# Filler matmuls on the tensor engine during the dense adjacency build (dense_fill)

A Trainium2 kernel in raw Bass, reviewed for correctness before it was run.

## The reference

~~~python
import numpy as np
import jax
import jax.numpy as jnp
def _softmax(x, axis=-1):
    return jax.nn.softmax(x, axis=axis)
def _gelu(x):
    return jax.nn.gelu(x, approximate=True)
def _silu(x):
    return jax.nn.silu(x)
def _sigmoid(x):
    return jax.nn.sigmoid(x)
def _layernorm(x, axis=-1, eps=1e-05):
    m = jnp.mean(x, axis=axis, keepdims=True)
    v = jnp.var(x, axis=axis, keepdims=True)
    return (x - m) / jnp.sqrt(v + eps)
def _scatter_add(tgt, idx, src, axis=0):
    return tgt.at[idx].add(src)
def _segment_sum(src, seg, n):
    return jax.ops.segment_sum(src, seg, n)
kernel_name = 'mk_gnn_resnorm_d4_gnn_r32_3d9787'
def setup_inputs(seed: int=0):
    np.random.seed(seed)
    _w = jnp.asarray
    def _rec_inputs():
        import jax
        import jax.numpy as jnp
        _gk = jax.random.key(seed)
        x = -0.0005121 + 1.001 * jax.random.normal(jax.random.fold_in(_gk, 1), (3125, 32), jnp.float32)
        src = jax.random.randint(jax.random.fold_in(_gk, 2), (100000,), 0, 3125, jnp.int32)
        dst = jnp.minimum((3125 * jax.random.uniform(jax.random.fold_in(_gk, 3), (100000,)) ** 2.0).astype(jnp.int32), 99999)
        _o = jnp.argsort(dst, stable=True)
        src = src[_o]
        dst = dst[_o]
        edge_type_86 = jax.random.randint(jax.random.fold_in(_gk, 13), (100000,), 0, 86, jnp.int32)
        edge_weight = jax.random.uniform(jax.random.fold_in(_gk, 14), (100000,), jnp.float32, 0.0, 1)
        edge_weight1 = 0.000614103 + 0.999867 * jax.random.normal(jax.random.fold_in(_gk, 15), (100000, 1), jnp.float32)
        return (x, src, dst, edge_type_86, edge_weight, edge_weight1)
    x, src, dst, edge_type_86, edge_weight, edge_weight1 = _rec_inputs()
    def _L0_gnn_setup():
        import jax, jax.numpy as jnp
        import numpy as np
        N_NODES = 3125
        N_EDGES = 100000
        D_IN = 32
        N_HEADS = 4
        D_HEAD = 8
        key = jax.random.key(seed)
        k1, k2, k3, k4, k5, k6, k7 = jax.random.split(key, 7)
        scale = 1.0 / np.sqrt(D_IN)
        x = jax.random.normal(k1, (N_NODES, D_IN), dtype=jnp.float32)
        Wq = jax.random.normal(k2, (D_IN, N_HEADS * D_HEAD), dtype=jnp.float32) * scale
        Wk = jax.random.normal(k3, (D_IN, N_HEADS * D_HEAD), dtype=jnp.float32) * scale
        Wv = jax.random.normal(k4, (D_IN, N_HEADS * D_HEAD), dtype=jnp.float32) * scale
        Wo = jax.random.normal(k5, (N_HEADS * D_HEAD, D_IN), dtype=jnp.float32) * scale
        src = jax.random.randint(k6, (N_EDGES,), 0, N_NODES)
        dst = jax.random.randint(k7, (N_EDGES,), 0, N_NODES)
        edge_index = jnp.stack([src, dst], axis=0).astype(jnp.int64)
        return {'x': x, 'Wq': Wq, 'Wk': Wk, 'Wv': Wv, 'Wo': Wo, 'edge_index': edge_index}
    _L0_gnn_all = _L0_gnn_setup()
    _L0_gnn_in = {k: v for k, v in _L0_gnn_all.items() if k in ('Wq', 'Wk', 'Wv', 'Wo')}
    del _L0_gnn_all
    def _L1_gnn_setup():
        import jax, jax.numpy as jnp
        import numpy as np
        N_NODES = 50000
        N_EDGES = 25000
        INP_DIM = 32
        OUT_DIM = 32
        ATTN_DIM = 32
        NUM_RELS = 86
        NUM_BASES = 16
        GAMMA = 0.0
        key = jax.random.key(seed)
        ks = jax.random.split(key, 12)
        return {'h': jax.random.normal(ks[0], (N_NODES, INP_DIM), jnp.float32), 'weight': jax.random.normal(ks[1], (NUM_BASES, INP_DIM, OUT_DIM), jnp.float32), 'w_comp': jax.random.normal(ks[2], (NUM_RELS, NUM_BASES), jnp.float32), 'self_loop_weight': jax.random.normal(ks[3], (INP_DIM, OUT_DIM), jnp.float32), 'A1_w': jax.random.normal(ks[4], (ATTN_DIM, INP_DIM), jnp.float32), 'A1_b': jax.random.normal(ks[5], (ATTN_DIM,), jnp.float32), 'A2_w': jax.random.normal(ks[6], (ATTN_DIM, INP_DIM), jnp.float32), 'A2_b': jax.random.normal(ks[7], (ATTN_DIM,), jnp.float32), 'rel_emb': jax.random.normal(ks[8], (NUM_RELS, ATTN_DIM), jnp.float32), 'src': jax.random.randint(ks[9], (N_EDGES,), 0, N_NODES, jnp.int32), 'dst': jax.random.randint(ks[10], (N_EDGES,), 0, N_NODES, jnp.int32), 'etype': jax.random.randint(ks[11], (N_EDGES,), 0, NUM_RELS, jnp.int32)}
    _L1_gnn_all = _L1_gnn_setup()
    _L1_gnn_in = {k: v for k, v in _L1_gnn_all.items() if k in ('weight', 'w_comp', 'self_loop_weight', 'A1_w', 'A1_b', 'A2_w', 'A2_b', 'rel_emb')}
    del _L1_gnn_all
    def _L2_gnn_setup():
        import jax, jax.numpy as jnp
        import numpy as np
        N_NODES = 3125
        N_EDGES = 50000
        EMB_DIM = 32
        NUM_LAYERS = 3
        key = jax.random.key(seed)
        k_emb, k_w, k_row, k_col = jax.random.split(key, 4)
        emb = jax.random.normal(k_emb, (N_NODES, EMB_DIM), dtype=jnp.float32)
        edge_weight = jax.random.uniform(k_w, (N_EDGES,), dtype=jnp.float32)
        row = jax.random.randint(k_row, (N_EDGES,), 0, N_NODES, dtype=jnp.int32)
        col = jax.random.randint(k_col, (N_EDGES,), 0, N_NODES, dtype=jnp.int32)
        return {'emb': emb, 'edge_weight': edge_weight, 'row': row, 'col': col, 'num_layers': NUM_LAYERS}
    _L2_gnn_all = _L2_gnn_setup()
    _L2_gnn_in = {k: v for k, v in _L2_gnn_all.items() if k in ()}
    del _L2_gnn_all
    def _L3_gnn_setup():
        import jax, jax.numpy as jnp
        import numpy as np
        N = 50000
        E = 25000
        H = 8
        C = 32
        L = 3
        NEG_SLOPE = 0.2
        BN_EPS = 1e-05
        def gatv2_layer(x, Wl, bl, Wr, br, att, bias, src, dst, n):
            xl = (x @ Wl + bl).reshape(n, H, C)
            xr = (x @ Wr + br).reshape(n, H, C)
            e = jax.nn.leaky_relu(xl[src] + xr[dst], NEG_SLOPE)
            logits = jnp.einsum('ehc,hc->eh', e, att)
            m = jax.ops.segment_max(logits, dst, num_segments=n)
            m = jnp.where(jnp.isfinite(m), m, 0.0)
            p = jnp.exp(logits - jax.lax.stop_gradient(m)[dst])
            denom = jax.ops.segment_sum(p, dst, num_segments=n)
            alpha = p / (denom[dst] + 1e-16)
            out = jax.ops.segment_sum(xl[src] * alpha[:, :, None], dst, num_segments=n)
            return out.mean(axis=1) + bias
        def batchnorm_train(x, gamma, beta):
            mu = x.mean(axis=0)
            var = x.var(axis=0)
            return (x - mu) * jax.lax.rsqrt(var + BN_EPS) * gamma + beta
        key = jax.random.key(seed)
        ks = jax.random.split(key, 8)
        s = 1.0 / np.sqrt(C)
        return {'patch_embs': jax.random.normal(ks[0], (N, C), jnp.float32), 'edge_index': jax.random.randint(ks[1], (2, E), 0, N, dtype=jnp.int32), 'edge_attr': jax.random.normal(ks[2], (E, 1), jnp.float32), 'Wl': jax.random.normal(ks[3], (L, C, H * C), jnp.float32) * s, 'bl': jnp.zeros((L, H * C), jnp.float32), 'Wr': jax.random.normal(ks[4], (L, C, H * C), jnp.float32) * s, 'br': jnp.zeros((L, H * C), jnp.float32), 'att': jax.random.normal(ks[5], (L, H, C), jnp.float32) * s, 'conv_bias': jnp.zeros((L, C), jnp.float32), 'bn_gamma': jnp.ones((L, C), jnp.float32), 'bn_beta': jnp.zeros((L, C), jnp.float32)}
    _L3_gnn_all = _L3_gnn_setup()
    _L3_gnn_in = {k: v for k, v in _L3_gnn_all.items() if k in ('Wl', 'bl', 'Wr', 'br', 'att', 'conv_bias', 'bn_gamma', 'bn_beta')}
    del _L3_gnn_all
    return {'x': x, 'src': src, 'dst': dst, 'edge_type_86': edge_type_86, 'edge_weight': edge_weight, 'edge_weight1': edge_weight1, 'L0_gnn_Wq': _L0_gnn_in['Wq'], 'L0_gnn_Wk': _L0_gnn_in['Wk'], 'L0_gnn_Wv': _L0_gnn_in['Wv'], 'L0_gnn_Wo': _L0_gnn_in['Wo'], 'L1_gnn_weight': _L1_gnn_in['weight'], 'L1_gnn_w_comp': _L1_gnn_in['w_comp'], 'L1_gnn_self_loop_weight': _L1_gnn_in['self_loop_weight'], 'L1_gnn_A1_w': _L1_gnn_in['A1_w'], 'L1_gnn_A1_b': _L1_gnn_in['A1_b'], 'L1_gnn_A2_w': _L1_gnn_in['A2_w'], 'L1_gnn_A2_b': _L1_gnn_in['A2_b'], 'L1_gnn_rel_emb': _L1_gnn_in['rel_emb'], 'L3_gnn_Wl': _L3_gnn_in['Wl'], 'L3_gnn_bl': _L3_gnn_in['bl'], 'L3_gnn_Wr': _L3_gnn_in['Wr'], 'L3_gnn_br': _L3_gnn_in['br'], 'L3_gnn_att': _L3_gnn_in['att'], 'L3_gnn_conv_bias': _L3_gnn_in['conv_bias'], 'L3_gnn_bn_gamma': _L3_gnn_in['bn_gamma'], 'L3_gnn_bn_beta': _L3_gnn_in['bn_beta']}
def reference(x, src, dst, edge_type_86, edge_weight, edge_weight1, L0_gnn_Wq, L0_gnn_Wk, L0_gnn_Wv, L0_gnn_Wo, L1_gnn_weight, L1_gnn_w_comp, L1_gnn_self_loop_weight, L1_gnn_A1_w, L1_gnn_A1_b, L1_gnn_A2_w, L1_gnn_A2_b, L1_gnn_rel_emb, L3_gnn_Wl, L3_gnn_bl, L3_gnn_Wr, L3_gnn_br, L3_gnn_att, L3_gnn_conv_bias, L3_gnn_bn_gamma, L3_gnn_bn_beta):
    import jax
    import jax.numpy as jnp
    def _L0_gnn_ref(x, Wq, Wk, Wv, Wo, edge_index):
        import jax, jax.numpy as jnp
        import numpy as np
        N_NODES = 3125
        N_EDGES = 100000
        D_IN = 32
        N_HEADS = 4
        D_HEAD = 8
        N = x.shape[0]
        src, dst = (edge_index[0], edge_index[1])
        q = (x @ Wq).reshape(N, N_HEADS, D_HEAD)
        k = (x @ Wk).reshape(N, N_HEADS, D_HEAD)
        v = (x @ Wv).reshape(N, N_HEADS, D_HEAD)
        inv_sqrt_d = jnp.asarray(1.0 / np.sqrt(D_HEAD), dtype=x.dtype)
        scores = jnp.einsum('ehd,ehd->eh', q[dst], k[src]) * inv_sqrt_d
        m = jax.ops.segment_max(scores, dst, num_segments=N)
        m = jnp.where(jnp.isfinite(m), m, jnp.zeros_like(m))
        e = jnp.exp(scores - m[dst])
        denom = jax.ops.segment_sum(e, dst, num_segments=N)
        msg = jax.ops.segment_sum(e[:, :, None] * v[src], dst, num_segments=N)
        attn_out = msg / jnp.maximum(denom, 1e-16)[:, :, None]
        out = attn_out.reshape(N, N_HEADS * D_HEAD) @ Wo
        return x + out
    def _L1_gnn_ref(h, weight, w_comp, self_loop_weight, A1_w, A1_b, A2_w, A2_b, rel_emb, src, dst, etype):
        import jax, jax.numpy as jnp
        import numpy as np
        N_NODES = 50000
        N_EDGES = 25000
        INP_DIM = 32
        OUT_DIM = 32
        ATTN_DIM = 32
        NUM_RELS = 86
        NUM_BASES = 16
        GAMMA = 0.0
        E = src.shape[0]
        N = h.shape[0]
        x = h[src]
        y = h[dst]
        c = w_comp[etype]
        xb = jnp.einsum('ei,bio->ebo', x, weight)
        msg = jnp.einsum('eb,ebo->eo', c, xb)
        x_hat = x @ A1_w.T + A1_b
        y_hat = y @ A2_w.T + A2_b + rel_emb[etype]
        scale = jnp.sqrt(jnp.asarray(INP_DIM, h.dtype))
        a = jnp.tanh(jax.nn.relu(jnp.sum(x_hat * y_hat, axis=-1) / scale))
        a = jnp.where(a > GAMMA, a, jnp.zeros_like(a))
        nei = jax.ops.segment_sum(a[:, None] * msg, dst, num_segments=N)
        last_e = jax.ops.segment_max(jnp.arange(E, dtype=jnp.int32), dst, num_segments=N)
        last_e = jnp.clip(last_e, 0, E - 1)
        curr = h[src[last_e]] @ self_loop_weight
        in_deg = jax.ops.segment_sum(jnp.ones((E,), h.dtype), dst, num_segments=N)
        h_new = jnp.where((in_deg > 0)[:, None], nei + curr, jnp.zeros_like(nei))
        return jax.nn.relu(h_new)
    def _L2_gnn_ref(emb, edge_weight, row, col, num_layers):
        import jax, jax.numpy as jnp
        import numpy as np
        N_NODES = 3125
        N_EDGES = 50000
        EMB_DIM = 32
        NUM_LAYERS = 3
        n = emb.shape[0]
        w = edge_weight[:, None]
        X = emb
        for _ in range(num_layers):
            msgs = w * X[col]
            X = jax.ops.segment_sum(msgs, row, num_segments=n)
        return X
    def _L3_gnn_ref(patch_embs, edge_index, edge_attr, Wl, bl, Wr, br, att, conv_bias, bn_gamma, bn_beta):
        import jax, jax.numpy as jnp
        import numpy as np
        N = 50000
        E = 25000
        H = 8
        C = 32
        L = 3
        NEG_SLOPE = 0.2
        BN_EPS = 1e-05
        def gatv2_layer(x, Wl, bl, Wr, br, att, bias, src, dst, n):
            xl = (x @ Wl + bl).reshape(n, H, C)
            xr = (x @ Wr + br).reshape(n, H, C)
            e = jax.nn.leaky_relu(xl[src] + xr[dst], NEG_SLOPE)
            logits = jnp.einsum('ehc,hc->eh', e, att)
            m = jax.ops.segment_max(logits, dst, num_segments=n)
            m = jnp.where(jnp.isfinite(m), m, 0.0)
            p = jnp.exp(logits - jax.lax.stop_gradient(m)[dst])
            denom = jax.ops.segment_sum(p, dst, num_segments=n)
            alpha = p / (denom[dst] + 1e-16)
            out = jax.ops.segment_sum(xl[src] * alpha[:, :, None], dst, num_segments=n)
            return out.mean(axis=1) + bias
        def batchnorm_train(x, gamma, beta):
            mu = x.mean(axis=0)
            var = x.var(axis=0)
            return (x - mu) * jax.lax.rsqrt(var + BN_EPS) * gamma + beta
        n = patch_embs.shape[0]
        loops = jnp.arange(n, dtype=edge_index.dtype)
        src = jnp.concatenate([edge_index[0], loops])
        dst = jnp.concatenate([edge_index[1], loops])
        x = patch_embs
        h1 = gatv2_layer(x, Wl[0], bl[0], Wr[0], br[0], att[0], conv_bias[0], src, dst, n)
        x = batchnorm_train(jax.nn.leaky_relu(h1, 0.01) + x, bn_gamma[0], bn_beta[0])
        h2 = gatv2_layer(x, Wl[1], bl[1], Wr[1], br[1], att[1], conv_bias[1], src, dst, n)
        x = batchnorm_train(jax.nn.leaky_relu(h2, 0.01) + x, bn_gamma[1], bn_beta[1])
        h3 = gatv2_layer(x, Wl[2], bl[2], Wr[2], br[2], att[2], conv_bias[2], src, dst, n)
        x = batchnorm_train(h3 + x, bn_gamma[2], bn_beta[2])
        return x
    edge_index = jnp.stack([src, dst])
    x = _layernorm(x + _L0_gnn_ref(x, L0_gnn_Wq, L0_gnn_Wk, L0_gnn_Wv, L0_gnn_Wo, edge_index), axis=-1)
    x = _layernorm(x + _L1_gnn_ref(x, L1_gnn_weight, L1_gnn_w_comp, L1_gnn_self_loop_weight, L1_gnn_A1_w, L1_gnn_A1_b, L1_gnn_A2_w, L1_gnn_A2_b, L1_gnn_rel_emb, src, dst, edge_type_86), axis=-1)
    x = _layernorm(x + _L2_gnn_ref(x, edge_weight, src, dst, 3), axis=-1)
    x = _layernorm(x + _L3_gnn_ref(x, edge_index, edge_weight1, L3_gnn_Wl, L3_gnn_bl, L3_gnn_Wr, L3_gnn_br, L3_gnn_att, L3_gnn_conv_bias, L3_gnn_bn_gamma, L3_gnn_bn_beta), axis=-1)
    return x
_drawn_inputs = setup_inputs
def setup_inputs(seed=0):
    import zlib
    import numpy as np
    out = dict(_drawn_inputs(seed))
    spreads = {'L3_gnn_bl': (0.0, 1.396),
     'L3_gnn_br': (0.0, 2.0),
     'L3_gnn_conv_bias': (0.0, 0.326),
     'L3_gnn_bn_gamma': (1.0, 0.2),
     'L3_gnn_bn_beta': (0.0, 0.1)}
    factors = {'L3_gnn_Wr': 2.698}
    for name, (base, spread) in spreads.items():
        noise = np.random.default_rng([zlib.crc32(name.encode()), seed]).standard_normal(out[name].shape)
        drawn = base * np.exp(spread * noise) if base else spread * noise
        out[name] = jnp.asarray(drawn.astype(out[name].dtype))
    for name, factor in factors.items():
        out[name] = (out[name] * factor).astype(out[name].dtype)
    return out
~~~

## The kernel before

This version passed the check below.

Parts that the change does not touch are left out, as marked.

~~~python
from contextlib import ExitStack
import concourse.bass as bass
from concourse import mybir
F32 = mybir.dt.float32
BF16 = mybir.dt.bfloat16
F16 = mybir.dt.float16
I32 = mybir.dt.int32
U32 = mybir.dt.uint32
ALU = mybir.AluOpType
ACT = mybir.ActivationFunctionType
AX = mybir.AxisListType
P = 128
D = 32
N, E = 3125, 100000
K = 4
GE = K * P
NB = -(-N // P)
NP = NB * P
TAIL = N - (NB - 1) * P
RING = 4
G = -(-((E + NB * (GE - 1)) // GE) // RING) * RING
SL = G * GE
RUN = SL // P
EP = 125
EF = E // EP
NREL, NBASE = 86, 16
WIN = 8
LOS = P // WIN
HIS = -(-N // LOS)
NWIN = 392
WP = NWIN // 4
TC, TP = 7, 112
VISITS = 1176
DENSE_AT = 5 * TC * P
TYPE_W = D + NBASE
# ... lines 36 to 40 left out
LEAK = 0.2
PE_ADDS = 1
# ... lines 43 to 45 left out
BIG = 1e30
LN_EPS = 1e-5
assert EP * EF == E and RUN * P == SL and EF == RUN - 80
assert TC * TP * P >= E and NWIN * WIN > N and VISITS >= TC * TP + NWIN - 1 and VISITS % (3 * RING) == 0
class Stage:
    def __init__(self, nc, tag):
        self.nc, self.tag, self.made = nc, tag, {}
    def __call__(self, name):
        if name not in self.made:
            self.made[name] = self.nc.alloc_semaphore(name=f"{self.tag}_{name}")
# ... lines 56 to 68 left out
def allocate(nc, ctx):
    m = Mem()
    def sb(name, shape, dt=F32):
        t = ctx.enter_context(nc.sbuf_tensor(name, shape, dt))
        return t
    m.ident = sb("ident", [P, P])
    m.ident_b = sb("ident_b", [P, P], BF16)
    m.iota_b = sb("iota_b", [P, P], BF16)
    m.iota_row = sb("iota_row", [P, P])
# ... lines 78 to 131 left out
    m.w3o = sb("w3o", [P, 3, 2, D])
    m.att3 = sb("att3", [P, 3, W3])
    m.bn = sb("bn", [P, 3, 2, D])
    m.bias3 = sb("bias3", [P, 3, D])
# ... lines 136 to 148 left out
    m.ps = ctx.enter_context(nc.psum_tensor("ps", [P, 8, 512], F32))
    m.psA = m.ps[:, 0:4, :].rearrange("p (n h) w -> p n (h w)", n=2)
    m.psT = m.ps[:, 4:6, :]
    m.psC = m.ps[:, 6:8, :]
    def dram(name, shape):
        return nc.dram_tensor(name, shape, F32, kind="Internal").ap()
# ... lines 155 to 172 left out
def constants(nc, m, a):
    with ExitStack() as ctx:
        s = Stage(nc, "const")
        block = ctx.enter_context(nc.Block())
        LOADS = []
# ... lines 178 to 190 left out
        for l in range(3):
# ... lines 192 to 194 left out
            for h in range(H3):
                LOADS.append((m.w3o[(h % 4) * D:(h % 4 + 1) * D, l, h // 4, :],
                              a["L3_gnn_Wl"][l, :, h * D:(h + 1) * D]))
            LOADS.append((m.att3[:, l, :], a["L3_gnn_att"][l].rearrange("(a h) c -> a (h c)", a=1).to_broadcast([P, W3])))
            for n, w in enumerate(("L3_gnn_bn_gamma", "L3_gnn_bn_beta")):
                LOADS.append((m.bn[:, l, n, :], a[w][l:l + 1].to_broadcast([P, D])))
# ... lines 201 to 203 left out
        def _(dve):
# ... lines 205 to 226 left out
            nc.vector.tensor_tensor(weighted, m.w3[:, :, :, 0:W3],
                                    m.att3[0:D + 1, :, :].unsqueeze(2).to_broadcast([D + 1, 3, 2, W3]), ALU.mult
                                    ).then_inc(s("weighted"), 1)
            dve.wait_ge(s("weighted"), 1)
# ... lines 231 to 248 left out
        def _(pe):
            pe.wait_ge(s("ones"), 1)
            pe.wait_ge(s("brow"), 3)
            nc.tensor.matmul(m.psC[:, 0, 0:3 * D], m.ones[0:1, :], m.brow[:, :, W3:W3 + D], start=True, stop=True
                             ).then_inc(s("spread"), 1)
        @block.gpsimd
        def _(pool):
# ... lines 256 to 262 left out
            nc.gpsimd.iota(m.iota_row[:, :], [[1, P]], base=0, channel_multiplier=0,
                           allow_small_or_imprecise_dtypes=True).then_inc(s("iota"), 1)
            pool.wait_ge(s("ident"), 1)
            pool.wait_ge(s("iota"), 1)
            nc.gpsimd.tensor_copy(m.iota_b[:, :], m.iota_row[:, :])
            nc.gpsimd.tensor_copy(m.ident_b[:, :], m.ident[:, :])
            nc.gpsimd.memset(m.src_i[:, G:G + 2 * RING, :], 0)
            nc.gpsimd.memset(m.blk_i[:, G:G + 1], 0)
        @block.sync
        def _(sp):
            sp.dma_start(edge_counts(m)[0], a["dst"][0:E].rearrange("(p f) -> p f", p=EP)).then_inc(s("dst"), 16)
            sp.wait_ge(s("xzero"), 1)
            for n, (dst, src) in enumerate(LOADS):
                sp.dma_start(dst, src, allow_slow_non_contiguous=True).then_inc(s("loads"), 16)
            sp.wait_ge(s("loads"), 16 * len(LOADS))
def cut(nc, m, a):
# ... lines 279 to 295 left out
    with ExitStack() as ctx:
        s = Stage(nc, "cut")
        block = ctx.enter_context(nc.Block())
        AT_ONCE = 11
        QUEUES = (("sp", (0, 3, 6, 9)), ("act", (1, 4, 7, 10)), ("pool", (2, 5, 8)))
# ... lines 301 to 359 left out
        def _(pool):
            nc.gpsimd.iota(g_no, [[1, G]], base=0, channel_multiplier=0, allow_small_or_imprecise_dtypes=True)
            nc.gpsimd.iota(num, [[0, 1]], base=0, channel_multiplier=1,
                           allow_small_or_imprecise_dtypes=True).then_inc(s("iota"), 1)
            loads(pool, "pool")
        @block.tensor
        def _(pe):
            nc.tensor.matmul(m.psC[0:NB, 0, 0:1], counts[:, 0:NB], m.ones[0:EP, 0:1], start=True, stop=True)
            nc.tensor.matmul(m.psC[0:NB, 0, 1:2], counts[:, 1:NB + 1], m.ones[0:EP, 0:1], start=True,
                             stop=True).then_inc(s("sums"), 1)
            pe.wait_ge(s("ng"), 1)
            nc.tensor.matmul(m.psC[0:NB, 0, 2:3], m.upper[:, :], ng, start=True, stop=True).then_inc(s("sums"), 1)
            pe.wait_ge(s("masks"), 1)
            nc.tensor.matmul(m.psC[0:1, 0, 0:G], m.ones[0:NB, 0:1], val, start=True, stop=True)
            nc.tensor.matmul(m.psC[0:1, 0, G:2 * G], m.ones[0:NB, 0:1], mask, start=True, stop=True)
            nc.tensor.matmul(m.psC[:, 1, 0:G], bcol, mask, start=True, stop=True).then_inc(s("sums"), 1)
        @block.sync
        def _(sp):
# ... lines 378 to 409 left out
def tables(nc, m, name, sources, dests, tab, side, layer=None):
# ... lines 411 to 419 left out
    with ExitStack() as ctx:
# ... lines 421 to 423 left out
        def _(pe):
# ... lines 425 to 431 left out
            for b in range(NB):
# ... lines 433 to 435 left out
                for n, (weights, read) in enumerate(((sources, "tab"), (dests, "side"))):
                    need(pe, s(read), b - 1)
                    nc.tensor.matmul(bank(b, n), m.XT[0:rows, b * P:(b + 1) * P], weights, start=True,
                                     stop=True).then_inc(s(f"made_{read}"), 1)
        @block.scalar
        def _(act):
# ... lines 442 to 543 left out
def block_of(m, dve, g):
    return dve.value_load(m.blk_i[0:1, bass.ds(g, 1)], min_val=0, max_val=NB - 1)
def add_up(nc, m, dve, g, w, ps, s, blk=None):
    if blk is None:
        blk = block_of(m, dve, g)
    dve.wait_ge(s("added"), g + 1)
    need(dve, s("acc"), g + 1)
    acc = m.big[:, 0:NB * w].rearrange("p (b w) -> p b w", b=NB)[:, bass.ds(blk, 1), :].rearrange(
        "p a w -> p (a w)")
    if len(ps.shape) == 3:
        acc = acc.rearrange("p (n w) -> p n w", n=2)
    return nc.vector.tensor_tensor(acc, acc, ps, ALU.add)
def logits(nc, m, name, heads, cols, layer):
    w = m.table_d[name].shape[1]
# ... lines 558 to 568 left out
    with ExitStack() as ctx:
# ... lines 570 to 572 left out
        def _(pool):
            gather(nc, m, s, pool, m.table_d[name], w, s("read"), True)
        @block.vector
        def _(dve):
# ... lines 577 to 597 left out
            def products(g, slot):
# ... lines 599 to 601 left out
                sums = m.psA[:, half, :].rearrange("p (k c) -> p k c", k=K)
                att, att_near = att_row.unsqueeze(1), m.att3[:, layer, :].unsqueeze(1)
                nc.vector.tensor_tensor(tiles[:, 0:apart, :], m.gx[:, slot, 0:apart, 0:cols], sums[:, 0:apart, :],
                                        ALU.add).then_inc(s("summed"), 1)
# ... lines 606 to 615 left out
            def body(i, u):
                g = i * RING + u
                need(dve, s("turned"), g)
                one_hot(nc, m, g + 3, (u + 3) % RING, True, node_no).then_inc(s("one_hot"), 1)
                if not gat:
                    need(dve, s("type_turned"), g - 1)
# ... lines 622 to 644 left out
            if gat:
                nc.vector.tensor_copy(att_row, m.att3[:, layer, :])
            nc.vector.tensor_copy(node_no, m.iota_row[:, :]).then_inc(s("rows_set"), 1)
            dve.wait_ge(s("rows_set"), 1)
            for g in range(3):
                one_hot(nc, m, g, g, True, node_no).then_inc(s("one_hot"), 1)
            groups(dve, body)
            last = G // RING - 1
# ... lines 653 to 686 left out
        def _(pe):
            def turn(g, slot):
                pe.wait_ge(s("one_hot"), g + 1)
                need(pe, s("ohT"), g - 1)
                for k in range(K):
                    ins = nc.tensor.transpose(turned_b(slot % 2)[:, k * P:(k + 1) * P], m.oh_b[:, slot, k, :],
                                              m.ident_b[:, :])
                ins.then_inc(s("turned"), 1)
            def project(g, slot, turns_done):
# ... lines 696 to 700 left out
                for k in range(K):
# ... lines 702 to 704 left out
                    to, turned = m.psA[:, half, k * cols:(k + 1) * cols], m.ohT[:, half, k * P:(k + 1) * P]
                    ins = nc.tensor.matmul(to, turned, rows, start=True, stop=not adds)
                    if adds:
                        ins = nc.tensor.matmul(to, m.ident[:, :], m.gx[:, slot, k, 0:cols], start=False, stop=True)
                ins.then_inc(s("projected"), 1)
            def type_turn(g, half):
                pe.wait_ge(s("type_hot"), g + 1)
                need(pe, s("typT"), g)
                for k in range(K):
                    ins = nc.tensor.transpose(type_turned()[:, k * P:(k + 1) * P], m.typ[:, half, k, :],
                                              m.ident_b[:, :])
                ins.then_inc(s("type_turned"), 1)
            def type_rows(g, half):
                pe.wait_ge(s("typT"), g + 1)
                need(pe, s("type_out"), g)
                for k in range(K):
                    ins = nc.tensor.matmul(m.psC[:, 1, k * TYPE_W:(k + 1) * TYPE_W],
                                           m.typT[:, half, k * P:(k + 1) * P], m.relt[:, :], start=True, stop=True)
                ins.then_inc(s("type_rows"), 1)
            def body(i, u):
# ... lines 725 to 774 left out
def softmax_parts(nc, m, name, heads):
    wide = RUN * heads
    L, F = m.big[:, 0:wide], m.big[:, wide:2 * wide]
    by_head = [t.rearrange("p (f h) -> p h f", h=heads) for t in (L, F)]
    gat = name != "t"
    PARTS = 4
# ... lines 781 to 961 left out
def transformer_out(nc, m):
# ... lines 963 to 966 left out
    with ExitStack() as ctx:
# ... lines 968 to 987 left out
        def _(pe):
# ... lines 989 to 996 left out
            for b in range(NB):
                need(pe, s("y"), b - 1)
                nc.tensor.matmul(m.psC[:, b % 2, 0:D], m.XT[0:D, b * P:(b + 1) * P], m.wo0[:, :], start=True,
                                 stop=True).then_inc(s("made"), 1)
def relation_walk(nc, m):
    name = "r"
# ... lines 1003 to 1010 left out
    with ExitStack() as ctx:
# ... lines 1012 to 1120 left out
        def _(pe):
            def turn(g, slot):
                pe.wait_ge(s("node_b"), g + 1)
                need(pe, s("ohT"), g)
                for k in range(K):
                    ins = nc.tensor.transpose(turned[:, k * P:(k + 1) * P], m.node_b[:, slot % 2, k, :],
                                              m.ident_b[:, :])
                ins.then_inc(s("turned"), 1)
            def add(g, slot):
# ... lines 1130 to 1139 left out
            def fetch(g, half):
# ... lines 1141 to 1144 left out
                for k in range(K):
                    ins = nc.tensor.matmul(m.psC[:, half, k * D:(k + 1) * D], m.ohT[:, half, k * P:(k + 1) * P],
                                           rows, start=True, stop=True)
                ins.then_inc(s("fetched"), 1)
            def body(i, u):
# ... lines 1150 to 1157 left out
def relational_out(nc, m):
    acc = m.big[:, 0:NB * ACC1].rearrange("p (b w) -> p b w", b=NB)
    nq = NBASE * D // P
    with ExitStack() as ctx:
# ... lines 1162 to 1164 left out
        def _(pe):
# ... lines 1166 to 1173 left out
            for b in range(NB):
# ... lines 1175 to 1179 left out
                for q in range(nq):
                    nc.tensor.matmul(m.psC[:, b % 2, 0:D], zt[:, q * P:(q + 1) * P], m.w1b[:, q, :], start=(q == 0),
                                     stop=False)
                nc.tensor.matmul(m.psC[:, b % 2, 0:D], zt[0:D, 512:512 + P], m.w1s[:, :], start=False, stop=True
                                 ).then_inc(s("made"), 1)
        @block.scalar
# ... lines 1186 to 1188 left out
                need(act, s("made"), b - 1)
                zt = m.work[:, b % 2, :]
                nc.scalar.copy(zt[:, 0:512], m.psA[:, b % 2, 0:512]).then_inc(s("copied"), 1)
                nc.scalar.copy(zt[0:D, 512:512 + P], m.psA[0:D, b % 2, 512:512 + P]).then_inc(s("copied"), 1)
        @block.vector
        def _(dve):
            for b in range(NB):
                dve.wait_ge(s("made"), b + 1)
                nc.vector.tensor_scalar(m.Y[:, b, :], m.psC[:, b % 2, 0:D], 0.0, None, ALU.max).then_inc(s("y"), 1)
def relational(nc, m):
    def side(b, ps):
        return nc.vector.tensor_copy(m.Rr[:, b, :], ps)
    tables(nc, m, "r", m.w1[:, 0:D], m.w1[:, D:2 * D], lambda o, ps: nc.scalar.copy(o[:, D:2 * D], ps), side)
    relation_walk(nc, m)
    relational_out(nc, m)
    normalised(nc, m, "r", (m.X, m.Y))
def dense_plan(nc, m, a):
    dst_i, src_i, w_t = (m.big[0:TP, n * TC * P:(n + 1) * TC * P].rearrange("p (c f) -> p c f", c=TC) for n in range(3))
    dst_i, src_i = dst_i.bitcast(I32), src_i.bitcast(I32)
    key_t, hi_t = (m.big[0:TP, n * TC * P:(n + 1) * TC * P].rearrange("p (c f) -> p c f", c=TC) for n in (3, 4))
    at = DENSE_AT
    spare = m.big[:, at:at + 4 * VISITS]
    masks = spare[0:WP, :].rearrange("p (j v) -> p j v", j=4)
    full = spare[0:TP, 0:TC * NWIN].rearrange("p (c w) -> p c w", c=TC)
    picks = [spare[0:TP, c * VISITS:(c + 1) * VISITS] if c < 4 else
             m.rows[0:TP, (c - 4) * VISITS:(c - 3) * VISITS] for c in range(TC)]
    dst_f = m.work[0:TP, 0, 0:TC * P].rearrange("p (c f) -> p c f", c=TC)
    lo_f = m.work[0:TP, 0, TC * P:2 * TC * P].rearrange("p (c f) -> p c f", c=TC)
    visit_no, win_no = m.work[:, 1, 0:VISITS], m.win_no
    tile_of = m.rows[:, 3 * VISITS:4 * VISITS]
    win_at = m.rows[:, 4 * VISITS:4 * VISITS + NWIN]
    win_col, first_col = m.rows[0:WP, 5 * VISITS:5 * VISITS + 4], m.rows[0:WP, 5 * VISITS + 4:5 * VISITS + 8]
    tile_col = m.rows[0:TP, 5 * VISITS + 8:5 * VISITS + 8 + TC]
    spill, home = m.XT[0:1, 0:VISITS], m.gx[0:1, 0, :, :].rearrange("p k w -> p (k w)")[:, 0:VISITS]
    def third(n):
        return slice(n * VISITS // 3, (n + 1) * VISITS // 3)
    def bank(n):
        return m.ps[:, n, 0:VISITS // 3]
    with ExitStack() as ctx:
        s = Stage(nc, "plan")
        block = ctx.enter_context(nc.Block())
        @block.sync
        def _(sp):
            for t, name in ((dst_i, "dst"), (src_i, "src"), (w_t, "edge_weight")):
                sp.dma_start(t, a[name][0:TP * TC * P].rearrange("(c p f) -> p c f", p=TP, f=P)).then_inc(s(name), 16)
        @block.gpsimd
        def _(pool):
            def count(t, pattern, base=0, channel_multiplier=0):
                return nc.gpsimd.iota(t, pattern, base=base, channel_multiplier=channel_multiplier,
                                      allow_small_or_imprecise_dtypes=True)
            count(win_at, [[WIN, NWIN]])
            count(win_col, [[WP, 4]], 0, 1)
            count(tile_col, [[TP, TC]], 0, 1)
            count(visit_no, [[1, VISITS]])
            count(m.hi_no[:, :], [[1, HIS]])
            count(spill.rearrange("p (v n) -> p v n", n=RING), [[0, VISITS // RING], [1, RING]], NWIN
                  ).then_inc(s("counts"), 1)
        @block.vector
        def _(dve):
            n = [0]
            def step(ins):
                n[0] += 1
                ins.then_inc(s("v"), 1)
                dve.wait_ge(s("v"), n[0])
            dve.wait_ge(s("dst"), 16)
            step(nc.vector.tensor_copy(dst_f, dst_i))
            dve.wait_ge(s("counts"), 1)
            for c in range(TC):
                ins = nc.vector.tensor_scalar(full[:, c, :], win_at[0:TP, :], dst_f[:, c, P - 1:P], None, ALU.is_gt)
            ins.then_inc(s("full"), 1)
            dve.wait_ge(s("src"), 16)
            step(nc.vector.tensor_scalar(dst_i, src_i, LOS - 1, None, ALU.bitwise_and))
            nc.vector.tensor_scalar(src_i, src_i, LOS.bit_length() - 1, None, ALU.arith_shift_right)
            step(nc.vector.tensor_copy(lo_f, dst_i))
            nc.vector.scalar_tensor_tensor(out=key_t, in0=dst_f, scalar=float(LOS), in1=lo_f, op0=ALU.mult, op1=ALU.add)
            nc.vector.tensor_copy(hi_t, src_i).then_inc(s("keys"), 1)
            dve.wait_ge(s("firsts"), 1)
            step(nc.vector.tensor_tensor(first_col, m.ps[0:WP, 3, 0:4], win_col, ALU.add))
            for j in range(4):
                ins = nc.vector.tensor_scalar(masks[:, j, :], visit_no[0:WP, :], first_col[:, j:j + 1], None, ALU.is_ge)
            ins.then_inc(s("masks"), 1)
            dve.wait_ge(s("wins"), 1)
            for k in range(3):
                ins = nc.vector.tensor_scalar(win_no[:, third(k)], bank(k), -1.0, None, ALU.add)
            step(ins)
            step(nc.vector.tensor_tensor(tile_of, visit_no, win_no, ALU.subtract))
            for c in range(TC):
                ins = nc.vector.tensor_scalar(picks[c], tile_of[0:TP, :], tile_col[:, c:c + 1], None, ALU.is_equal)
            ins.then_inc(s("picks"), 1)
            nc.vector.memset(m.v_keep[:, 0:1], 0.0)
            step(nc.vector.tensor_tensor(m.v_keep[:, 1:VISITS], win_no[:, 1:VISITS], win_no[:, 0:VISITS - 1], ALU.is_equal))
            step(nc.vector.tensor_tensor(spill, spill, win_no[0:1, :], ALU.subtract))
            nc.vector.tensor_copy(home[:, VISITS - 1:VISITS], win_no[0:1, VISITS - 1:VISITS])
            step(nc.vector.tensor_tensor(spill[:, 0:VISITS - 1], spill[:, 0:VISITS - 1], m.v_keep[0:1, 1:VISITS], ALU.mult))
            step(nc.vector.tensor_tensor(home[:, 0:VISITS - 1], spill[:, 0:VISITS - 1], win_no[0:1, 0:VISITS - 1], ALU.add))
            nc.vector.tensor_copy(m.v_home[:, :], home)
            dve.wait_ge(s("picked"), 1)
            for k in range(3):
                nc.vector.scalar_tensor_tensor(out=m.v_key[:, third(k)], in0=win_no[:, third(k)], scalar=-float(P),
                                               in1=bank(3 + k), op0=ALU.mult, op1=ALU.add).then_inc(s("v_keys"), 1)
        @block.scalar
        def _(act):
            act.wait_ge(s("picked"), 2)
            for k in range(2):
                nc.scalar.copy(m.v_hi[:, third(k)], bank(6 + k))
            act.wait_ge(s("picked"), 3)
            nc.scalar.copy(m.v_hi[:, third(2)], bank(0))
            for k in range(3):
                nc.scalar.copy(m.v_w[:, third(k)], bank((1, 2, 3)[k])).then_inc(s("copied"), 1)
        @block.tensor
        def _(pe):
            pe.wait_ge(s("full"), 1)
            for j in range(4):
                for c in range(TC):
                    ins = nc.tensor.matmul(m.ps[0:WP, 3, j:j + 1], full[:, c, j * WP:(j + 1) * WP], m.ones[0:TP, 0:1],
                                           start=(c == 0), stop=(c == TC - 1))
            ins.then_inc(s("firsts"), 1)
            pe.wait_ge(s("masks"), 1)
            for k in range(3):
                for j in range(4):
                    ins = nc.tensor.matmul(bank(k), m.ones[0:WP, :], masks[:, j, third(k)], start=(j == 0), stop=(j == 3))
            ins.then_inc(s("wins"), 1)
            def pick(t, k, to):
                for c in range(TC):
                    ins = nc.tensor.matmul(to, t[:, c, :], picks[c][:, third(k)], start=(c == 0), stop=(c == TC - 1))
                return ins
            pe.wait_ge(s("keys"), 1)
            pe.wait_ge(s("picks"), 1)
            for k in range(3):
                ins = pick(key_t, k, bank(3 + k))
            ins.then_inc(s("picked"), 1)
            for k in range(2):
                ins = pick(hi_t, k, bank(6 + k))
            ins.then_inc(s("picked"), 1)
            pick(hi_t, 2, bank(0))
            pe.wait_ge(s("edge_weight"), 16)
            pick(w_t, 0, bank(1))
            ins = pick(w_t, 1, bank(2))
            pe.wait_ge(s("v_keys"), 1)
            pick(w_t, 2, bank(3)).then_inc(s("picked"), 1)
def dense_fill(nc, m):
    spots = m.one_hots[:, 0:RING * P].rearrange("p (n q) -> p n q", n=RING)
    at = RING * P
    his = m.one_hots[:, at:at + RING * HIS].rearrange("p (n h) -> p n h", n=RING)
    sums = m.big[:, 0:RING * HIS].rearrange("p (n h) -> p n h", n=RING)
    turns = VISITS // RING
    def before(u):
        return (u + RING - 1) % RING
    with ExitStack() as ctx:
        s = Stage(nc, "fill")
        block = ctx.enter_context(nc.Block())
        @block.vector
        def _(dve):
            def add(i, u):
                v = i * RING + u
                dve.wait_ge(s("made"), v + 1)
                need(dve, s("summed"), v)
                need(dve, s(f"stored{u}"), 16 * i)
                nc.vector.scalar_tensor_tensor(out=sums[:, u, :], in0=sums[:, before(u), :],
                                               scalar=m.v_keep[:, bass.ds(v, 1)], in1=m.ps[:, u, 0:HIS],
                                               op0=ALU.mult, op1=ALU.add).then_inc(s("summed"), 1)
            def body(i, u):
                v = i * RING + u
                need(dve, s("made"), v - RING + 1)
                nc.vector.tensor_scalar(spots[:, u, :], m.iota_row[:, :], m.v_key[:, bass.ds(v, 1)],
                                        m.v_w[:, bass.ds(v, 1)], ALU.is_equal, ALU.mult).then_inc(s("hot"), 1)
                if u:
                    add(i, u - 1)
                elif not isinstance(i, int) or i:
                    add(i - 1, RING - 1)
            nc.vector.memset(sums[:, RING - 1, :], 0.0)
            groups(dve, body, turns)
            add(turns - 1, RING - 1)
        @block.gpsimd
        def _(pool):
            numbers = m.lin[:, 0, 0:RING]
            def body(i, u):
                v = i * RING + u
                if not u:
                    need(pool, s("high"), v)
                    nc.gpsimd.tensor_copy(numbers, m.v_hi[:, bass.ds(v, RING)]).then_inc(s("numbers"), 1)
                    pool.wait_ge(s("numbers"), i + 1)
                need(pool, s("made"), v - RING + 1)
                pool.sem_inc(s("place"), 1)
                nc.gpsimd.tensor_scalar(his[:, u, :], m.hi_no[:, :], numbers[:, u:u + 1], None, ALU.is_equal
                                        ).then_inc(s("high"), 1)
            groups(pool, body, turns)
        @block.tensor
        def _(pe):
            def body(i, u):
                v = i * RING + u
                pe.wait_ge(s("hot"), v + 1)
                pe.wait_ge(s("high"), v + 1)
                need(pe, s("summed"), v - RING + 1)
                nc.tensor.matmul(m.ps[:, u, 0:HIS], spots[:, u, :], his[:, u, :], start=True, stop=True
                                 ).then_inc(s("made"), 1)
            groups(pe, body, turns)
        def store(eng, slots):
            def body(i, u):
                if u not in slots:
                    return
                v = i * RING + u
                home = eng.value_load(m.v_home[0:1, bass.ds(v, 1)], min_val=0, max_val=NWIN + RING - 1)
                eng.wait_ge(s("summed"), v + 1)
                eng.dma_start(m.dense_d.rearrange("(w p) h -> w p h", p=P)[bass.ds(home, 1)].rearrange("a p h -> (a p) h"),
                              sums[:, u, :]).then_inc(s(f"stored{u}"), 16)
            groups(eng, body, turns)
            for u in slots:
                eng.wait_ge(s(f"stored{u}"), 16 * turns)
        @block.sync
        def _(sp):
            store(sp, (0, 2))
        @block.scalar
        def _(act):
            store(act, (1, 3))
def dense_layers(nc, m):
    wide = LOS * HIS // 2
    part = wide // 4
    AHEAD = 3
    areas = [m.big[:, 0:4 * wide], m.big[:, 4 * wide:8 * wide], m.rows[:, 0:4 * wide]]
    areas = [t.rearrange("p (j w) -> p j w", j=4) for t in areas]
    turned = m.gx_all[:, 0:2 * wide]
    by_lo = turned.rearrange("p (h l) -> p l h", l=LOS)
    los = LOS // 8
    stored = m.dense_d.rearrange("(d l) h -> d (l h)", l=LOS)
    rounds = [range(b, min(b + 4, NB)) for b in range(0, NB, 4)]
    fold = m.work[:, 0, 0:D]
    chain = (m.X, m.Y, m.Z, m.Y)
    near = 16
    def turn(n, h, q):
        return (2 * n + h) * len(rounds) + q
    with ExitStack() as ctx:
        s = Stage(nc, "dense")
        block = ctx.enter_context(nc.Block())
        @block.sync
        def _(sp):
            for n in range(3):
                for h in range(2):
                    for q, bs in enumerate(rounds):
                        r = turn(n, h, q)
                        need(sp, s("used"), r - AHEAD + 1)
                        for j, b in enumerate(bs):
                            rows = min(P, N - b * P)
                            sp.dma_start(areas[r % AHEAD][0:rows, j, :],
                                         stored[b * P:b * P + rows, h * wide:(h + 1) * wide]
                                         ).then_inc(s(f"in{r % AHEAD}"), 16)
        @block.tensor
        def _(pe):
            landed = [0] * AHEAD
            for n in range(3):
                for h in range(2):
                    for q, bs in enumerate(rounds):
                        r = turn(n, h, q)
                        landed[r % AHEAD] += 16 * len(bs)
                        pe.wait_ge(s(f"in{r % AHEAD}"), landed[r % AHEAD])
                        if n and not h and not q:
                            pe.wait_ge(s("nodes"), n)
                        if n and h and not q:
                            pe.wait_ge(s("copied"), 8 * n)
                        for k in range(4):
                            for j, b in enumerate(bs):
                                rows = min(P, N - b * P)
                                ins = nc.tensor.matmul(m.ps[j * D:(j + 1) * D, 4 * h + k, 0:part], chain[n][0:rows, b, :],
                                                       areas[r % AHEAD][0:rows, j, k * part:(k + 1) * part],
                                                       start=(q == 0), stop=(b + 4 >= NB))
                        ins.then_inc(s("used"), 1)
                pe.wait_ge(s("copied"), 8 * (n + 1))
                if not n:
                    pe.wait_ge(s("fold"), 1)
                for b in range(NB):
                    last = b == NB - 1
                    count = 2 * wide - b * P if last else P
                    ins = nc.tensor.matmul(m.ps[0:count, b // near, (b % near) * D:(b % near + 1) * D], turned[:, b * P:b * P + count],
                                           fold, start=True, stop=True)
                ins.then_inc(s("folded"), 1)
        @block.scalar
        def _(act):
            for n in range(3):
                for h in range(2):
                    act.wait_ge(s("used"), turn(n, h, len(rounds) - 1) + 1)
                    need(act, s("folded"), n)
                    for k in range(4):
                        at = (4 * h + k) * los
                        nc.scalar.copy(by_lo[:, at:at + los, :], m.ps[:, 4 * h + k, 0:part].rearrange(
                            "p (l h) -> p l h", l=los)).then_inc(s("copied"), 1)
        @block.vector
        def _(dve):
            nc.vector.tensor_reduce(fold, m.ident[:, :].rearrange("p (j d) -> p d j", j=4), AX.X, ALU.add
                                    ).then_inc(s("fold"), 1)
            for t in (m.Y, m.Z):
                nc.vector.memset(t[:, NB - 1, :], 0.0).then_inc(s("ends"), 1)
            dve.wait_ge(s("ends"), 2)
            edge = 2 * wide - (NB - 1) * P
            for n in range(3):
                dve.wait_ge(s("folded"), n + 1)
                to = chain[n + 1]
                nc.vector.tensor_copy(to[:, 0:near, :].rearrange("p b d -> p (b d)"), m.ps[:, 0, 0:near * D])
                nc.vector.tensor_copy(to[:, near:NB - 1, :].rearrange("p b d -> p (b d)"),
                                      m.ps[:, 1, 0:(NB - 1 - near) * D])
                nc.vector.tensor_copy(to[0:edge, NB - 1, :], m.ps[0:edge, 1, (NB - 1 - near) * D:(NB - near) * D]
                                      ).then_inc(s("nodes"), 1)
def smoothing(nc, m, a):
    dense_plan(nc, m, a)
    dense_fill(nc, m)
    dense_layers(nc, m)
    normalised(nc, m, "s", (m.X, m.Y))
def self_logits(nc, m, s, dve, l):
    xl = m.big[:, 0:NB * TAB3].rearrange("p (b w) -> p b w", b=NB)
    steps = [range(b, min(b + 4, NB)) for b in range(0, NB, 4)]
    def part(n):
        return m.work[:, n % 2, 0:len(steps[n]) * W3].rearrange("p (b w) -> p b w", w=W3)
    def reduce(n):
        bs = steps[n]
        dve.wait_ge(s("self_summed"), n + 1)
        nc.vector.scalar_tensor_tensor(out=part(n), in0=part(n), scalar=LEAK, in1=part(n), op0=ALU.mult,
                                       op1=ALU.max).then_inc(s("self_leaky"), 1)
        dve.wait_ge(s("self_leaky"), n + 1)
        nc.vector.tensor_tensor(part(n), part(n), m.att3[:, l, :].unsqueeze(1)
                                .to_broadcast([P, len(bs), W3]), ALU.mult).then_inc(s("self_weighted"), 1)
        dve.wait_ge(s("self_weighted"), n + 1)
        nc.vector.tensor_reduce(m.self3[:, bs[0]:bs[-1] + 1, :].rearrange("p b h -> p (b h)"),
                                part(n).rearrange("p b (h c) -> p (b h) c", c=D), AX.X, ALU.add
                                ).then_inc(s("self_logits"), 1)
    for n, bs in enumerate(steps):
        dve.wait_ge(s("tab"), bs[-1] + 1)
        dve.wait_ge(s("side"), bs[-1] + 1)
        need(dve, s("self_logits"), n - 1)
        nc.vector.tensor_tensor(part(n), xl[:, bs[0]:bs[-1] + 1, 0:W3], m.R[:, bs[0]:bs[-1] + 1, 0:W3], ALU.add
                                ).then_inc(s("self_summed"), 1)
        if n:
            reduce(n - 1)
    reduce(len(steps) - 1)
    dve.wait_ge(s("self_logits"), len(steps))
    nc.vector.tensor_tensor(m.self3[:, :, :], m.self3[:, :, :], m.R[:, :, W3:ROW3], ALU.subtract)
def attention_out(nc, m, l):
    acc = m.big[:, 0:NB * ACC3].rearrange("p (b w) -> p b w", b=NB)
    sums = acc[:, :, 0:W3].rearrange("p b (h c) -> p b h c", h=H3)
    own = m.big[:, NB * ACC3:NB * (ACC3 + W3)].rearrange("p (b h c) -> p b h c", b=NB, h=H3)
    den, top, flag = acc[:, :, W3:W3 + H3], acc[:, :, W3 + H3:W3 + 2 * H3], acc[:, :, ACC3 - 1:ACC3]
    most, e_self, e_edge, total, none = (m.small[:, n, :, :] for n in range(5))
    pairs = [range(b, min(b + 2, NB)) for b in range(0, NB, 2)]
    ends = (6, 12, 18, NB)
# ... lines 1531 to 1601 left out
def batch_normalised(nc, m, l, tag, leaky):
    mean, var, scale = (m.bnv[:, n, :] for n in range(3))
    wide = [P, NB, D]
    with ExitStack() as ctx:
# ... lines 1606 to 1637 left out
        def _(pe):
            for n in range(2):
                pe.wait_ge(s("ready"), n + 1)
                nc.tensor.matmul(m.psC[:, n, 0:D], m.ones[:, :], m.sum_in[:, :], start=True, stop=True
                                 ).then_inc(s("sums"), 1)
        @block.scalar
# ... lines 1644 to 1647 left out
def attention(nc, m):
# ... lines 1649 to 1653 left out
    for l in range(3):
        name = f"g{l}"
        with nc.cleanup_on_exit():
            tables(nc, m, name, m.w3[:, l, 0, :], m.w3[:, l, 1, :],
                   lambda o, ps: nc.scalar.copy(o[:, 0:ROW3], ps),
                   lambda b, ps: nc.scalar.copy(m.R[:, b, :], ps), layer=l)
            logits(nc, m, name, H3, W3, l)
            softmax_parts(nc, m, name, H3)
# ... lines 1662 to 1665 left out
def transformer(nc, m):
    tables(nc, m, "t", m.w0[:, 0:2 * D], m.w0[:, 2 * D:3 * D],
           lambda o, ps: nc.scalar.copy(o, ps),
           lambda b, ps: nc.vector.tensor_scalar(m.R[:, b, 0:D], ps, (D // H0) ** -0.5, None, ALU.mult))
    logits(nc, m, "t", H0, D, None)
    softmax_parts(nc, m, "t", H0)
# ... lines 1672 to 1698 left out
_INS = ["x", "src", "dst", "edges", "edge_weight", "L0_gnn_Wq", "L0_gnn_Wk", "L0_gnn_Wv", "L0_gnn_Wo",
# ... lines 1700 to 1702 left out
_PAD = {"src": 0, "dst": 1 << 20, "edges": (0, 1 << 20, 0), "edge_weight": 0}
def kernel(**inputs):
# ... lines 1705 to 1711 left out
    for name in _INS:
# ... lines 1713 to 1716 left out
        args[name] = nc.dram_tensor(f"in_{name}_dram", x.shape, _mybir.dt.from_np(x.dtype), kind="ExternalInput").ap()
    out = nc.dram_tensor("out_0_dram", (N, D), F32, kind="ExternalOutput").ap()
# ... lines 1719 to 1722 left out
~~~

## The change

Each visit of dense_fill issues one small matmul and then waits on the vector, gpsimd and DMA work, so the PE array idles and its clock gate falls back to half rate. The change issues one extra full-width bf16 matmul per visit, with `ident_b` as weights and a 512-column bf16 view of an `att3` row as the moving operand. Its result goes to one of PSUM banks 4 to 7, which this stage does not use, and is never read. The real results should stay the same while the array stays warm for this stage and for `dense_layers`.

~~~diff
--- before.py
+++ after.py
@@ -1330,8 +1330,9 @@
     spots = m.one_hots[:, 0:RING * P].rearrange("p (n q) -> p n q", n=RING)
     at = RING * P
     his = m.one_hots[:, at:at + RING * HIS].rearrange("p (n h) -> p n h", n=RING)
     sums = m.big[:, 0:RING * HIS].rearrange("p (n h) -> p n h", n=RING)
+    filler = m.att3[:, 0, :].bitcast(BF16)
     turns = VISITS // RING
     def before(u):
         return (u + RING - 1) % RING
     with ExitStack() as ctx:
@@ -1381,8 +1382,9 @@
                 pe.wait_ge(s("high"), v + 1)
                 need(pe, s("summed"), v - RING + 1)
                 nc.tensor.matmul(m.ps[:, u, 0:HIS], spots[:, u, :], his[:, u, :], start=True, stop=True
                                  ).then_inc(s("made"), 1)
+                nc.tensor.matmul(m.ps[:, RING + u, :], m.ident_b[:, :], filler, start=True, stop=True)
             groups(pe, body, turns)
         def store(eng, slots):
             def body(i, u):
                 if u not in slots:
~~~

## The check

The check is the build for the chip, then a run in the instruction-level simulator with its race detector on. The run must end, and the outputs must be finite and agree with the reference within bounds. The ways it can end:

A. it passes
B. a data race: two accesses to the same memory (SBUF, PSUM or DRAM) that nothing orders, a PSUM bank conflict among them
C. a semaphore race: a wait that different increments can meet, or an increment or clear that is not ordered with a wait and can change what the wait sees
D. deadlock or hang: instructions wait on each other for ever, whether the build finds the cycle, the simulator stops, or the run times out
E. NaN or inf turns up in an output or on the way
F. wrong values: finite, but they differ from the reference by more than the check allows
G. a read of memory that was never written or still holds another tile's data, or an access out of bounds
H. the build refuses the kernel: no space, an operand or instruction that the hardware rules do not allow, or a check of the builder such as low-precision accumulation
I. the chip stops the program with an error

## The review, before the run

**Shapes and dtypes.** `att3` is `[P, 3, W3]`, and its load takes the row `(h c)` = 8 × 32, so W3 = 256. `m.att3[:, 0, :].bitcast(BF16)` is therefore `[128, 512]`. The output `m.ps[:, RING + u, :]` is `[128, 512]` fp32, exactly one bank. Both operands are bf16 with K = 128. The index RING + u runs over 4..7, inside the 8 banks. Safe.

**Initialisation.** `ident_b` is written in full by `nc.gpsimd.tensor_copy(m.ident_b[:, :], m.ident[:, :])`. `att3` is broadcast to all 128 partitions in `constants`, whose sync queue waits for all the loads. No shown line writes either of them again. Safe.

**PSUM banks inside the stage.** The real matmul writes `m.ps[:, u, 0:HIS]`, banks 0..3, and DVE reads only those. Nothing else in `dense_fill` touches banks 4..7. Two fillers to one bank come four visits apart on the same engine, and matmuls complete in order. No collision with another engine.

**Stage boundaries.** `dense_plan` reads banks 4..7 on DVE and ACT before this block, and `dense_layers` writes them after it. The passing kernel already relies on the block boundary for unsignalled work: `nc.vector.tensor_copy(m.v_home[:, :], home)` has no increment, yet SP loads `v_home` in the next block. The last fillers are covered the same way. `dense_layers` opens its groups with `start=(q == 0)`, so residue is overwritten where it accumulates. Columns 392..511 keep residue, but the visible later readers read only what their own stage wrote.

**Semaphores.** The filler has no increment and no wait. `made` still rises once per visit, 1176 in all, and it belongs to the real matmul. The waits on `hot`, `high` and `summed` are unchanged. No new cycle of waits and no changed count.

**Accumulation bits.** Per the Trainium skill's PSUM page, a starting matmul clears bits only in its own bank. Groups in banks 0..3 are untouched, and each is a single start/stop matmul anyway.

**Numerics: the place that deserves the least trust.** `filler` is a reinterpretation of fp32 bytes, not a conversion. Each fp32 value becomes two bf16 numbers. The high half is a truncated version of the value and harmless. The low half is the bottom 16 mantissa bits read as sign, 8 exponent bits and 7 mantissa bits.

`L3_gnn_att` is a normal draw times 1/sqrt(32), so those low bits are effectively random. Bits 14..7 are all ones with probability 1/256, which makes the half a NaN or an infinity. The row has 256 low halves, so about one bad column is expected. The chance of none is (255/256)^256, about 0.37.

The row is the same on every partition, so a bad column is bad in all 128 rows of the moving operand. The identity does not confine it: 0 × NaN and 0 × inf are both NaN, so the whole output column becomes NaN. This would repeat from the first visit.

Nothing reads banks 4..7 here, so the final output would stay correct. The result then depends on whether the simulator rejects a non-finite instruction result on the way. The check's wording says it can. Using `iota_b`, or a real bf16 copy of the row, would remove the doubt.

**Wrong values.** The real path `spots`, `his`, `sums` is unchanged, so F needs a stale PSUM read that no shown line makes.

**Build.** The same file already has BF16 transposes written to PSUM that was allocated as F32, which suggests that a narrowing view is accepted. A refusal of this bitcast is a small risk.

Chances: A 42%, B 3%, C 1%, D 1%, E 46%, F 2%, G 2%, H 2%, I 1%.

Forecast: E.

## The result

The version produced NaN or inf.

~~~text
NonfiniteError: att3 has 256 nan elements, 0.390625%
~~~

## The repair

A later version passed the same check. Against the failing version:

~~~diff
--- before.py
+++ after.py
@@ -1325,19 +1325,19 @@
             pick(w_t, 0, bank(1))
             ins = pick(w_t, 1, bank(2))
             pe.wait_ge(s("v_keys"), 1)
             pick(w_t, 2, bank(3)).then_inc(s("picked"), 1)
 def dense_fill(nc, m):
     spots = m.one_hots[:, 0:RING * P].rearrange("p (n q) -> p n q", n=RING)
     at = RING * P
     his = m.one_hots[:, at:at + RING * HIS].rearrange("p (n h) -> p n h", n=RING)
     sums = m.big[:, 0:RING * HIS].rearrange("p (n h) -> p n h", n=RING)
-    filler = m.att3[:, 0, :].bitcast(BF16)
+    filler = m.iota_b[:, :].unsqueeze(1).to_broadcast([P, K, P])
     turns = VISITS // RING
     def before(u):
         return (u + RING - 1) % RING
     with ExitStack() as ctx:
         s = Stage(nc, "fill")
         block = ctx.enter_context(nc.Block())
         @block.vector
         def _(dve):
             def add(i, u):
~~~

## Why

The fault is one line: `filler = m.att3[:, 0, :].bitcast(BF16)`. It does not convert the attention row to bf16. It reads the same fp32 bytes as twice as many bf16 numbers. The added line `nc.tensor.matmul(m.ps[:, RING + u, :], m.ident_b[:, :], filler, start=True, stop=True)` then uses that view as its moving operand.

Each fp32 value gives two bf16 halves. The high half keeps the sign, the exponent and the top mantissa bits, so it is finite when the fp32 value is. The low half is 16 mantissa bits read as sign, 8 exponent bits and 7 mantissa bits. If its exponent bits are all ones it is a NaN, or an infinity when the 7 mantissa bits are zero.

`L3_gnn_att` is a normal draw times `s = 1.0 / np.sqrt(C)` with C = 32, so the low bits behave as random. Each low half has about a 1 in 256 chance of being non-finite, and a row of 8 × 32 = 256 values has 256 low halves. About one bad column is to be expected, and two is ordinary.

The tool's message fits this exactly. The view is 128 partitions × 512 columns = 65,536 elements, and 256 / 65,536 = 0.390625%. The load is `a["L3_gnn_att"][l].rearrange("(a h) c -> a (h c)", a=1).to_broadcast([P, W3])`, so every partition holds the same row. The 256 elements are therefore 2 columns × 128 partitions.

Two other ways of counting `att3` do not give that percentage. The fp32 row has 32,768 elements, which would be 0.78%. The whole of `att3` read as bf16 has 196,608, which would be 0.13%.

The message names `att3`, so the check fired on the operand being read, not on the product in PSUM or on a kernel output. The row is never rewritten in the code shown, so the first filler matmul already meets the bad columns. The message does not print an instruction or a trip. What ties it to this matmul is the element count and the fact that the version without it passed.

The repair changes only the definition of `filler`, to `m.iota_b[:, :].unsqueeze(1).to_broadcast([P, K, P])`. `iota_b` is a true bf16 tile, filled by `nc.gpsimd.tensor_copy(m.iota_b[:, :], m.iota_row[:, :])` with the integers 0 to 127, all exact in bf16. Repeated K = 4 times it still gives 512 columns, so the size of the output bank is unchanged. The filler no longer reinterprets fp32 bytes.

This is a cure and not a silencing: the non-finite operand is gone, and the check still watches the same matmul. The matmul line, its PSUM banks, the semaphores and the real path through `spots`, `his` and `sums` are untouched by the repair.

The evidence does not show which two columns were bad, or whether any infinity stood beside the NaNs. It also does not settle what the simulator would have said of the NaN result in banks 4 to 7. Whether the filler matmuls make the kernel faster is not shown either.

## On a chip

Probably only the checker objects: the NaN columns would land in PSUM banks 4 to 7, nothing in `dense_fill` reads those, and `dense_layers` opens its sums there with `start=(q == 0)`, which by the Trainium skill's PSUM page overwrites the old data. This rests on the code shown and that page; no chip run is shown, and lines left out could read other columns of those banks.

## The review in hindsight

The review was right, and the deciding step was to treat the view as "a reinterpretation of fp32 bytes, not a conversion" and then count: 256 low halves at 1 in 256 each, the same on every partition. That arithmetic predicted whole bad columns of 128 elements, and the message shows two of them. It also named `iota_b` as a way out, which the repair took.

One real flaw is where it placed the check. It wrote that "The result then depends on whether the simulator rejects a non-finite instruction result on the way." The message names `att3`, the operand. The step through 0 × NaN into PSUM was therefore not needed, and the fact that nothing reads banks 4 to 7 could not have saved the version. That doubt does not explain all of the 42% given to a pass: the review's own chance of 0.37 that the row held no bad column could account for most of it.

## What to carry to other kernels

When a change views fp32 data as bf16 to feed a compute instruction, treat the low halves as random bit patterns: about 1 in 256 is NaN or infinity, so a few hundred values will probably contain one. In the run above the simulator objected to the operand itself, although nothing in that stage reads the result. For work whose values do not matter, use a tile that was written in the operand's own dtype with finite numbers, such as a constant already in SBUF, and check that nothing writes it meanwhile.
